# A change to a kernel

A Trainium2 kernel in Tile for eight cores. Each change is traced through the code before it is run; then its result is given, and at the end why.

## The inputs

From the reference program:

~~~python
kernel_name = 'mk_recurrent_d1_jaxref_r8_281d79'
~~~

The reference program's inputs, by name, type and shape, before any split over the cores:

~~~text
L0_attn_x: bfloat16 [16, 256, 128]
L0_attn_Wq: bfloat16 [128, 128]
L0_attn_Aq: bfloat16 [128, 8]
L0_attn_Bq: bfloat16 [8, 128]
L0_attn_Wk: bfloat16 [128, 128]
L0_attn_Ak: bfloat16 [128, 8]
L0_attn_Bk: bfloat16 [8, 128]
L0_attn_Wv: bfloat16 [128, 128]
L0_attn_Av: bfloat16 [128, 8]
L0_attn_Bv: bfloat16 [8, 128]
L0_attn_Wp: bfloat16 [128, 128]
L0_ffn_W1: bfloat16 [8, 128, 512]
L0_ffn_b1: bfloat16 [8, 512]
L0_ffn_W2: bfloat16 [8, 512, 128]
L0_ffn_b2: bfloat16 [8, 128]
L0_ffn_Wr: bfloat16 [128, 8]
L0_ffn_br: bfloat16 [8]
~~~

## The kernel

This version passes the check below.

~~~python
import contextlib
import numpy as np
import ml_dtypes
import concourse.bass as bass
import concourse.tile as tile
from concourse import mybir
from concourse.libnrt import PhysicalAddress, get_dma_mask_from_physical, logical_to_physical_core_id
BF = mybir.dt.bfloat16
F16 = mybir.dt.float16
F32 = mybir.dt.float32
ACTF = mybir.ActivationFunctionType
OP = mybir.AluOpType
AX = mybir.AxisListType
NEG = -1.0e30
MROW = 11
MSC = 64.0
CAP = 128
def input_shard_spec():
    return {"L0_attn_x": (("core_a", "core_b", "hbm"), None, None)}
def _bc(ap, axis, n):
    shape = list(ap.shape)
    shape[axis] = n
    return ap.broadcast_to(shape)
def _consts():
    ident = np.eye(128)
    k = np.arange(32)[:, None]
    c = np.arange(32)[None, :]
    u = np.arange(224)[None, :]
    tri1 = np.where((c > k) | (k == 31), NEG, 0.0)
    win1 = np.where(k == 31, u < 96, (u - 96 == k)).astype(np.float64)
    tri2 = np.where((k > c) | (k == 0), NEG, 0.0)
    win2 = np.where(k == 0, u >= 128, (u - 96 == k)).astype(np.float64)
    mc = np.tile(np.concatenate([tri1, tri2, win1, win2], axis=1), (4, 1))
    jt = np.zeros((128, 256))
    for p in range(128):
        if p % 32 in (8, 9, 10):
            jt[p] = np.arange(256)
        if p % 32 == MROW:
            jt[p] = MSC
    start = 2.0 ** (-(2.0 ** (-(4 - 3))))
    slopes = [np.float32(start * start**i) for i in range(16)]
    al = np.zeros((128, 4), np.float32)
    for g in range(4):
        for r in range(4):
            s = np.float32(slopes[4 * g + r])
            for k in range(3):
                part = np.float32(s.astype(ml_dtypes.bfloat16))
                al[32 * r + 8 + k, g] = -part
                s = np.float32(s - part)
    rank = np.tile(8.0 - np.arange(8), (128, 1))
    base = np.tile(float(CAP) * np.arange(8), (128, 1))
    before = np.arange(128)[:, None] < np.arange(128)[None, :]
    p = np.arange(128)[:, None]
    slot = np.concatenate([p + CAP * np.arange(8), CAP * p, CAP * p + CAP, 0 * p + CAP * np.arange(9)], axis=1)
    return (
        np.concatenate([ident, al, rank, base], axis=1).astype(ml_dtypes.bfloat16),
        np.concatenate([jt, mc, before], axis=1).astype(ml_dtypes.bfloat16),
        np.arange(8 * CAP)[None, :].astype(np.float16),
        slot.astype(np.float32),
    )
def kernel(tc, ins, outs):
    nc = tc.nc
    x_d = ins["L0_attn_x"]
    out = outs[0]
    ca_np, cb_np, ci_np, cs_np = _consts()
    ca_d = nc.inline_tensor(ca_np, name="ca")
    cb_d = nc.inline_tensor(cb_np, name="cb")
    ci_d = nc.inline_tensor(ci_np, name="ci")
    cs_d = nc.inline_tensor(cs_np, name="cs")
    with (
        tc.sbuf_pool(name="s", bufs=1) as s,
        tc.sbuf_pool(name="w", bufs=2) as w,
        tc.psum_pool(name="pa", bufs=2) as pa,
        tc.psum_pool(name="pf", bufs=1) as pf,
        tc.psum_pool(name="pg", bufs=1) as pg,
        tc.psum_pool(name="py", bufs=1) as py,
        tc.psum_pool(name="pm", bufs=1) as pm,
    ):
        x = s.tile([128, 2, 2, 128], BF, name="x")
        ca = s.tile([128, 148], BF, name="ca")
        cb = s.tile([128, 896], BF, name="cb")
        ci = s.tile([128, 8 * CAP], F16, name="ci")
        cs = s.tile([128, 19], F32, name="cs")
        la = s.tile([128, 3, 32], BF, name="la")
        lb = s.tile([128, 128], BF, name="lb")
        wqkv = s.tile([128, 3, 128], BF, name="wqkv")
        wp = s.tile([128, 128], BF, name="wp")
        wr = s.tile([128, 8], BF, name="wr")
        br = s.tile([128, 8], BF, name="br")
        b1 = s.tile([128, 512], BF, name="b1")
        cst = s.tile([128, 128], BF, name="cst")
        nots = s.tile([128, 512], F16, name="nots")
        w1 = s.tile([128, 8, 512], BF, name="w1")
        w2 = s.tile([128, 8, 4, 128], BF, name="w2")
        nc.vector.memset(la[:], 0.0)
        with tc.manual_schedule(engines={mybir.EngineType.SP, mybir.EngineType.Activation}):
            nc.sync.dma_start(out=x[:], in_=x_d[:, :, :].rearrange("b (p c) d -> p b c d", c=2))
            tiny = s.tile([128, 4], F32, name="tiny")
            tiny3 = s.tile([128, 4], F32, name="tiny3")
            nc.vector.memset(tiny[:], 1.0)
            nc.scalar.activation(tiny3[:], tiny[:], ACTF.Exp)
            nc.sync.dma_start(out=ca[:], in_=ca_d[:, :])
            for i, n in enumerate("qkv"):
                (nc.scalar, nc.scalar, nc.sync)[i].dma_start(out=la[:, i, 0:8], in_=ins["L0_attn_A" + n][:, :])
                nc.gpsimd.dma_start(out=lb[32 * i : 32 * i + 8, :], in_=ins["L0_attn_B" + n][:, :])
            for i, n in enumerate("qkv"):
                (nc.scalar, nc.sync, nc.sync)[i].dma_start(out=wqkv[:, i], in_=ins["L0_attn_W" + n][:, :])
            nc.sync.dma_start(out=wr[:], in_=ins["L0_ffn_Wr"][:, :])
            nc.sync.dma_start(out=cb[:], in_=cb_d[:, :])
            nc.sync.dma_start(out=br[:], in_=_bc(ins["L0_ffn_br"][:].unsqueeze(0), 0, 128))
            nc.sync.dma_start(out=ci[:], in_=_bc(ci_d[:, :], 0, 128))
            nc.sync.dma_start(out=cs[:], in_=cs_d[:, :])
            nc.sync.dma_start(out=wp[:], in_=ins["L0_attn_Wp"][:, :])
            for h in range(2):
                es = slice(4 * h, 4 * h + 4)
                nc.sync.dma_start(out=w1[:, es], in_=ins["L0_ffn_W1"][es].rearrange("e d h -> d e h"))
                nc.sync.dma_start(out=w2[:, es], in_=ins["L0_ffn_W2"][es].rearrange("e (p c) d -> p e c d", c=4))
        ident = ca[:, 0:128]
        alb = ca[:, 128:132]
        rank = ca[:, 132:140]
        base = ca[:, 140:148]
        before = cb[:, 768:896]
        jt = cb[:, 0:256]
        tri = cb[:, 256:320].rearrange("p (m c) -> p m c", m=2)
        win = cb[:, 320:768].rearrange("p (m u) -> p m u", m=2)
        mhalf = s.tile([128, 4], F32, name="mhalf")
        wz = s.tile([128, 512], BF, name="wz")
        ones = s.tile([128, 128], BF, name="ones")
        every = [s.tile([128, 7, 256], BF, name=f"every{b}") for b in range(2)]
        nc.vector.memset(wz[:], 0.0)
        nc.gpsimd.memset(mhalf[:], -0.5)
        tiny2 = s.tile([128, 4], F32, name="tiny2")
        nc.gpsimd.tensor_tensor(tiny2[:], mhalf[:], mhalf[:], OP.mult)
        psel = s.tile([128, 16, 32], BF, name="psel")
        nc.vector.memset(psel[:], 0.0)
        nc.vector.memset(ones[:], 1.0)
        nc.vector.memset(every[0][:], 0.0)
        nc.vector.memset(every[1][:, 3:7], 0.0)
        nc.gpsimd.tensor_copy(psel[:, :, 0:8], ident.rearrange("p (h d) -> p h d", d=8))
        psel = psel[:].rearrange("p h d -> p (h d)")
        nm = [s.tile([128, 128], BF, name=f"nm{i}") for i in range(2)]
        v1 = s.tile([128, 4, 16, 9], F16, name="v1")
        pz = py.tile([128, 512], F32, name="pz", tag="y")
        def pre(n):
            for _ in range(n):
                nc.tensor.matmul(pz[:], wz[:, 0:128], wz[:], start=True, stop=True)
        pre(6)
        al = s.tile([128, 4], F32, name="al")
        st = s.tile([128, 4, 6], F32, name="st")
        mv = s.tile([128, 4, 2], F32, name="mv")
        ve = s.tile([128, 4], F32, name="ve")
        rstd = s.tile([128, 4], F32, name="rstd")
        xn = s.tile([128, 4, 128], F16, name="xn")
        xc = x[:].rearrange("p b c d -> p (b c) d")
        aT = s.tile([96, 128], BF, name="aT")
        xT = s.tile([128, 4, 128], BF, name="xT")
        we = s.tile([128, 3, 128], F16, name="we")
        wqT = s.tile([128, 512], F16, name="wqT")
        wkT = s.tile([128, 512], F16, name="wkT")
        wvT = s.tile([128, 128], F16, name="wvT")
        xnT = s.tile([128, 2, 256], F16, name="xnT")
        xnT2 = xnT[:].rearrange("d b t -> d (b t)")
        wpT = s.tile([128, 128], BF, name="wpT")
        mcs = s.tile([128, 4, 8], F32, name="mcs")
        lgc = s.tile([128, 4, 8], F32, name="lgc")
        lmx = s.tile([128, 4], F32, name="lmx")
        eqm = s.tile([128, 4, 8], F32, name="eqm")
        idx = s.tile([128, 4], BF, name="idx")
        oh = s.tile([128, 4, 8], BF, name="oh")
        pc = s.tile([128, 4, 8], F32, name="pc")
        sid = s.tile([128, 4], F32, name="sid")
        sidh = s.tile([128, 4], F16, name="sidh")
        sidb = s.tile([128, 512], F16, name="sidb")
        flag = s.tile([128, 1], mybir.dt.int32, name="flag")
        qT = [s.tile([128, 2, 256], F16, name=f"qT{g}") for g in range(4)]
        kT = [s.tile([128, 2, 256], F16, name=f"kT{g}") for g in range(4)]
        with tc.manual_schedule(
            engines={mybir.EngineType.PE, mybir.EngineType.DVE, mybir.EngineType.Activation, mybir.EngineType.Pool}
        ):
            for c in range(4):
                nc.vector.bn_stats(st[:, c], xc[:, c])
            for c in range(4):
                nc.vector.bn_aggr(mv[:, c], st[:, c])
            nc.vector.tensor_scalar(ve[:], mv[:, :, 1], 1e-5, None, OP.add)
            nc.gpsimd.tensor_tensor(rstd[:], ve[:], mhalf[:], OP.pow)
            nc.vector.tensor_copy(al[:], alb)
            paT = pf.tile([96, 128], BF, name="paT", tag="f")
            nc.tensor.transpose(paT[:], la[:].rearrange("p n r -> p (n r)"), ident)
            nc.scalar.activation(aT[:], paT[:], ACTF.Copy, scale=2.0)
            pt = pg.tile([128, 4, 128], BF, name="pt", tag="g")
            for c in range(4):
                nc.tensor.transpose(pt[:, c], xc[:, c], ident)
            nc.scalar.copy(xT[:], pt[:])
            pab = pa.tile([128, 2, 512], F32, name="pab", tag="a")
            pav = pm.tile([128, 128], F32, name="pav", tag="m")
            for i in range(3):
                dst = pab[:, i, 0:128] if i < 2 else pav[:]
                nc.tensor.matmul(dst, aT[32 * i : 32 * i + 8, :], lb[32 * i : 32 * i + 8, :], start=True, stop=True)
            pre(2)
            nc.vector.tensor_tensor(we[:, 0:2], pab[:, :, 0:128], wqkv[:, 0:2], OP.add)
            pwq = pf.tile([128, 512], F32, name="pwq", tag="f")
            nc.tensor.matmul(pwq[:], we[:, 0], psel, start=True, stop=True)
            pwk = pg.tile([128, 512], F32, name="pwk", tag="g")
            nc.tensor.matmul(pwk[:], we[:, 1], psel, start=True, stop=True)
            prl = pa.tile([128, 2, 512], F32, name="prl", tag="a")
            rl = prl[:, 0, 0:40].rearrange("p (n e) -> p n e", e=8)
            for c in range(4):
                nc.tensor.matmul(rl[:, c], xT[:, c], wr[:], start=True, stop=True)
            nc.tensor.matmul(rl[:, 4], ones[:], wr[:], start=True, stop=True)
            nc.vector.tensor_tensor(mcs[:], _bc(mv[:, :, 0:1], 2, 8), _bc(rl[:, 4:5], 1, 4), OP.mult)
            for c in range(4):
                nc.vector.tensor_scalar(xn[:, c], xc[:, c], mv[:, c, 0:1], rstd[:, c : c + 1], OP.subtract, OP.mult)
            nc.vector.tensor_tensor(lgc[:], rl[:, 0:4], mcs[:], OP.subtract)
            nc.vector.tensor_tensor(we[:, 2], pav[:], wqkv[:, 2], OP.add)
            ptn0 = py.tile([128, 2, 128], F32, name="ptn0", tag="y")
            ptn1 = pm.tile([128, 2, 128], F32, name="ptn1", tag="m")
            for c in range(2):
                nc.tensor.matmul(ptn0[:, c], xn[:, c], ident, start=True, stop=True)
            nc.tensor.matmul(ptn1[:, 1], xn[:, 3], ident, start=True, stop=True)
            nc.tensor.matmul(ptn1[:, 0], xn[:, 2], ident, start=True, stop=True)
            nc.scalar.activation(wqT[:], pwq[:], ACTF.Copy, scale=1.0 / np.sqrt(8.0))
            nc.scalar.copy(wkT[:], pwk[:])
            nc.scalar.copy(xnT[:, 0].rearrange("d (p c) -> d p c", c=2), ptn0[:].rearrange("d c p -> d p c"))
            nc.vector.tensor_copy(xnT[:, 1].rearrange("d (p c) -> d p c", c=2), ptn1[:].rearrange("d c p -> d p c"))
            nc.vector.tensor_tensor(lgc[:], lgc[:], _bc(rstd[:].unsqueeze(2), 2, 8), OP.mult)
            nc.vector.tensor_tensor(lgc[:], lgc[:], _bc(br[:].unsqueeze(1), 1, 4), OP.add)
            nc.vector.tensor_reduce(lmx[:], lgc[:], axis=AX.X, op=OP.max)
            nc.gpsimd.memset(v1[:], 1.0)
            nc.gpsimd.memset(every[1][:, 0:3], 0.0)
            for i in range(2):
                nc.gpsimd.memset(nm[i][:], 0.0)
            nc.gpsimd.memset(b1[:], 0.0)
            nc.gpsimd.memset(cst[:], 0.0)
            nc.gpsimd.memset(nots[:], 1.0)
            def qk(g, bq, bk):
                pq = bq[0].tile([128, 512], F32, name="pq", tag=bq[1])
                pk = bk[0].tile([128, 512], F32, name="pk", tag=bk[1])
                nc.tensor.matmul(pq[:], wqT[:, g * 128 : g * 128 + 128], xnT2, start=True, stop=True)
                nc.tensor.matmul(pk[:], wkT[:, g * 128 : g * 128 + 128], xnT2, start=True, stop=g == 0)
                if g > 0:
                    nc.tensor.matmul(pk[:], ident, _bc(jt.unsqueeze(1), 1, 2), start=False, stop=True)
                nc.scalar.activation(
                    qT[g][:].rearrange("p b t -> p (b t)"), pq[:], ACTF.Identity, bias=al[:, g : g + 1]
                )
                return pk
            def kadd(g, pk):
                pkv = pk[:].rearrange("p (b t) -> p b t", b=2)
                if g == 0:
                    nc.vector.tensor_tensor(kT[g][:], pkv, _bc(jt.unsqueeze(1), 1, 2), OP.add)
                elif g < 3:
                    nc.scalar.copy(kT[g][:], pkv)
                else:
                    nc.vector.tensor_copy(kT[g][:], pkv)
            rankb = _bc(rank.unsqueeze(1), 1, 4)
            kadd(0, qk(0, (pf, "f"), (pg, "g")))
            nc.vector.tensor_tensor(eqm[:], lgc[:], _bc(lmx[:].unsqueeze(2), 2, 8), OP.is_equal)
            nc.vector.tensor_tensor(eqm[:], eqm[:], rankb, OP.mult)
            nc.vector.tensor_reduce(idx[:], eqm[:], axis=AX.X, op=OP.max)
            nc.vector.tensor_tensor(oh[:], rankb, _bc(idx[:].unsqueeze(2), 2, 8), OP.is_equal)
            pk1 = qk(1, (py, "y"), (pm, "m"))
            pwv = pa.tile([128, 2, 512], F32, name="pwv", tag="a")
            nc.tensor.matmul(pwv[:, 0, 0:128], we[:, 2], ident, start=True, stop=True)
            pwp = pwv[:, 1, 64:128].bitcast(BF)
            nc.tensor.transpose(pwp, wp[:], ident)
            nc.scalar.copy(wvT[:], pwv[:, 0, 0:128])
            nc.scalar.activation(wpT[:], pwp, ACTF.Copy, scale=0.5)
            kadd(1, pk1)
        nc.sync.dma_start(out=b1[0:8], in_=ins["L0_ffn_b1"][:, :])
        nc.sync.dma_start(out=cst[32:40], in_=ins["L0_ffn_b2"][:, :])
        sel = s.tile([128, 4, 8 * CAP], F16, name="sel")
        selT = s.tile([128, 8, 512], F16, name="selT")
        xg = s.tile([128, 8 * CAP], F16, name="xg")
        Y = s.tile([128, 8, 128], BF, name="Y")
        yacc = {}
        b1v = b1[:].rearrange("e (p c) -> e p c", c=4)
        def positions():
            pp = pf.tile([128, 5, 8], F32, name="pp", tag="f")
            nc.tensor.matmul(pp[:, 0:4], before, oh[:], start=True, stop=False, skip_group_check=True)
            for k in range(1, 5):
                nc.tensor.matmul(pp[:, k:5], ones[:], oh[:, 0 : 5 - k], start=False, stop=k == 4, skip_group_check=True)
            return pp
        def slots(pp):
            nc.vector.scalar_tensor_tensor(
                pc[:], pp[:, 0:4], CAP - 1.0, _bc(base.unsqueeze(1), 1, 4), OP.min, OP.add
            )
            nc.vector.tensor_reduce(flag[:], pp[:, 4], axis=AX.X, op=OP.max)
            nc.vector.tensor_tensor(pc[:], pc[:], oh[:], OP.mult)
        def slot_ids():
            nc.vector.tensor_reduce(sid[:], pc[:], axis=AX.X, op=OP.add)
            nc.vector.tensor_copy(sidh[:], sid[:])
        def bcast_slots():
            ps = pf.tile([128, 2, 2, 128], F32, name="psid", tag="f")
            for c in range(4):
                nc.tensor.matmul(
                    ps[:, c // 2, c % 2], _bc(sidh[:, c : c + 1], 1, 128), ident, start=True, stop=True
                )
            nc.scalar.copy(sidb[:].rearrange("d (b p c) -> d b c p", b=2, c=2), ps[:])
        def vproj():
            ps = pg.tile([128, 4, 128], F32, name="pv", tag="g")
            for c in range(4):
                nc.tensor.matmul(ps[:, c], xnT2[:, c * 128 : c * 128 + 128], wvT[:], start=True, stop=True)
            nc.scalar.copy(v1[:, :, :, 0:8], ps[:].rearrange("p c (h d) -> p c h d", d=8))
        def select(c):
            nc.vector.tensor_scalar(sel[:, c], ci[:], sid[:, c : c + 1], None, OP.is_equal)
        def selectT(eng, e):
            eng.tensor_scalar(selT[:, e], sidb[:], cs[:, e : e + 1], None, OP.is_equal)
        def absent():
            lt = w.tile([8, 512], F16, name="lt", bufs=1)
            nc.gpsimd.tensor_scalar(lt[:], sidb[0:8], cs[0:8, 8:9], None, OP.is_lt)
            nc.gpsimd.tensor_scalar(nots[0:8], sidb[0:8], cs[0:8, 9:10], None, OP.is_ge)
            nc.gpsimd.tensor_tensor(nots[0:8], nots[0:8], lt[:], OP.add)
        def gather(h):
            ps = (pf, pg)[h].tile([128, 512], F32, name="pxg", tag="fg"[h])
            cols = slice(512 * h, 512 * h + 512)
            for c in range(4):
                nc.tensor.matmul(ps[:], xn[:, c], sel[:, c, cols], start=c == 0, stop=c == 3)
            if h == 0:
                nc.scalar.copy(xg[:, cols], ps[:])
            else:
                nc.vector.tensor_copy(xg[:, cols], ps[:])
        hs = {}
        def up(e, act):
            ps = pf.tile([128, 4, 128], F32, name="ph", tag="f")
            w1v = w1[:, e].rearrange("d (p c) -> d p c", c=4)
            for c in range(4):
                nc.tensor.matmul(ps[:, c], w1v[:, :, c], xg[:, CAP * e : CAP * e + CAP], start=True, stop=False)
                nc.tensor.matmul(ps[:, c], b1v[:, :, c], _bc(ident[:, e : e + 1], 1, CAP), start=False, stop=True)
            h = w.tile([128, 4, 128], BF, name="h", bufs=3)
            if act:
                nc.scalar.activation(h[:], ps[:], ACTF.Relu)
            else:
                nc.vector.tensor_scalar(h[:], ps[:], 0.0, None, OP.max)
            hs[e] = h
        def down(e):
            q, i = divmod(e, 4)
            if i == 0:
                yacc["g"] = pg.tile([128, 4, 128], F32, name="pY", tag="g")
            ps = yacc["g"]
            for c in range(4):
                nc.tensor.matmul(ps[:, i], hs[e][:, c], w2[:, e, c], start=c == 0, stop=c == 3)
            if i == 3:
                nc.vector.tensor_copy(Y[:, 4 * q : 4 * q + 4], ps[:])
                nc.sync.dma_start(out=cst[4 * q : 4 * q + 4], in_=Y[CAP - 1 : CAP, 4 * q : 4 * q + 4])
        def unsort(e):
            if e == 0:
                yacc["y"] = py.tile([128, 512], F32, name="yT", tag="y")
            nc.tensor.matmul(yacc["y"][:], Y[:, e], selT[:, e], start=e == 0, stop=False)
        def consts():
            nc.tensor.matmul(yacc["y"][:], cst[:], nots[:], start=False, stop=True)
        def dense():
            yT = yacc["y"]
            nc.tensor.matmul(yT[:], wz[:, 0:128], wz[:], start=True, stop=False)
            with tc.For_i(0, 8) as e:
                ge = w.tile([128, 512], F16, name="ge", bufs=1)
                xm = w.tile([128, 512], F16, name="xm", bufs=1)
                lo, hi = cs[:, bass.ds(e + 10, 1)], cs[:, bass.ds(e + 11, 1)]
                nc.vector.tensor_scalar(ge[:], sidb[:], lo, None, OP.is_ge)
                nc.vector.scalar_tensor_tensor(ge[:], sidb[:], hi, ge[:], OP.is_lt, OP.mult)
                nc.vector.tensor_tensor(xm[:], ge[:], xnT2, OP.mult)
                w1v = w1[:, bass.ds(e, 1)].rearrange("d o (p c) -> d (o p) c", c=4)
                for c in range(4):
                    ps = pf.tile([128, 512], F32, name="phd", tag="f")
                    nc.tensor.matmul(ps[:], w1v[:, :, c], xm[:], start=True, stop=False)
                    nc.tensor.matmul(ps[:], b1v[:, :, c], _bc(ident[:, bass.ds(e, 1)], 1, 512), start=False, stop=True)
                    h = w.tile([128, 512], BF, name="hd", bufs=2)
                    nc.scalar.activation(h[:], ps[:], ACTF.Relu)
                    w2v = w2[:, bass.ds(e, 1), c].rearrange("d o p -> d (o p)")
                    nc.tensor.matmul(yT[:], w2v, h[:], start=False, stop=False, skip_group_check=True)
            nc.tensor.matmul(yT[:], cst[32:40], _bc(ones[32:40, 0:1], 1, 512), start=False, stop=True)
        mx = [s.tile([128, 4, 4, 3], F32, name=f"mx{b}") for b in range(2)]
        def rows(n):
            b, g, rr = n // 8, (n // 2) % 4, n % 2
            return b, g, rr
        def masks(S, k, r, m):
            rg = slice(32 * r, 32 * r + 32)
            for blk in range(4):
                dg = S[:, k].rearrange("p (n c) -> p n c", c=128)[:, 0:4:2, 32 * blk : 32 * blk + 32]
                yield dg, win[rg, m, 96 - 32 * blk : 224 - 32 * blk], _bc(tri[rg, m : m + 1], 1, 2)
        def s1(n):
            b, g, rr = rows(n)
            S = pa.tile([128, 2, 512], F32, name="S", tag="a")
            ops = []
            for k in range(2):
                r = 2 * rr + k
                q = qT[g][32 * r : 32 * r + MROW, b]
                kk = kT[g][32 * r : 32 * r + MROW, b]
                ops.append([
                    (S[:, k, 128:384], q[:, 128:256], kk[:, 0:256]),
                    (S[:, k, 0:128], q[:, 0:128], kk[:, 0:128]),
                    *masks(S, k, r, 0),
                ])
            return S, ops
        def emit(lists):
            for t, step in enumerate(zip(*lists)):
                for dst, lh, rh in step:
                    nc.tensor.matmul(dst, lh, rh, start=t == 0, stop=t == len(lists[0]) - 1, skip_group_check=True)
        def rowmax(n, S):
            b, g, rr = rows(n)
            nc.vector.tensor_reduce(
                mx[b][:, g, 2 * rr : 2 * rr + 2, :],
                S[:, :, 0:384].rearrange("p k (n c) -> p k n c", c=128),
                axis=AX.X,
                op=OP.max,
            )
        def fold(n):
            b, g, rr = rows(n)
            m = mx[b][:, g, 2 * rr : 2 * rr + 2]
            t = nm[n % 2]
            nc.vector.tensor_copy(t[:, 0:2], m[:, :, 0])
            nc.vector.tensor_tensor(t[:, 2:4], m[:, :, 1], m[:, :, 2], OP.max)
        mts = {}
        NDMA = 14
        sel4 = s.tile([128, 4], F16, name="sel4")
        nc.gpsimd.tensor_scalar(sel4[:], ident[:, 0:4], MSC, None, OP.mult)
        def fold_b(n):
            b, g, rr = rows(n)
            if "m" not in yacc:
                yacc["m"] = pm.tile([128, 512], F32, name="mall", tag="m")
            ps = yacc["m"][:, 384:448].bitcast(BF)
            nc.tensor.transpose(ps, nm[n % 2][:], ident)
            mt = w.tile([128, 128], F16, name="mT", bufs=4)
            nc.scalar.activation(mt[:], ps, ACTF.Copy, scale=-1.0 / MSC)
            if n < NDMA:
                p0 = 64 * rr + MROW
                for q in range(2):
                    nc.sync.dma_start(
                        out=qT[g][p0 : p0 + 33 : 32, b, 128 * q : 128 * q + 128], in_=mt[2 * q : 2 * q + 2, :]
                    )
            else:
                mts[n] = mt
        o = s.tile([128, 2, 2, 128], BF, name="o")
        oT = s.tile([128, 2, 256], BF, name="oT")
        pend = {}
        po = {}
        def s2(n):
            b, g, rr = rows(n)
            S = pa.tile([128, 2, 512], F32, name="S", tag="a")
            hi = MROW + 1 if n < NDMA else MROW
            ops = []
            for k in range(2):
                r = 2 * rr + k
                q = qT[g][32 * r : 32 * r + hi, b]
                kk = kT[g][32 * r : 32 * r + hi, b]
                ops.append([
                    (S[:, k, 0:256], kk[:, 0:128], q[:, 0:256]),
                    (S[:, k, 256:384], kk[:, 128:256], q[:, 128:256]),
                    *masks(S, k, r, 1),
                ])
            return S, ops
        def submax(n, S):
            if n >= NDMA:
                for k in range(2):
                    for blk in range(3):
                        c = k if blk == 0 else 2 + k
                        nc.tensor.matmul(
                            S[:, k, 128 * blk : 128 * blk + 128],
                            _bc(sel4[:, c : c + 1], 1, 128),
                            mts[n][:],
                            start=False,
                            stop=False,
                            skip_group_check=True,
                        )
        def probs(n, S):
            P = w.tile([128, 2, 384], F16, name="P", bufs=3)
            nc.scalar.activation(P[:], S[:, :, 0:384], ACTF.Exp)
            pend[n] = P
        def pv(n):
            b, g, rr = rows(n)
            P = pend.pop(n)
            if n % 8 == 0:
                po[b] = yacc["m"][:, 0:288].rearrange("p (q h d) -> p q h d", q=2, h=16)
            p = po[b]
            for k in range(2):
                hh = 4 * g + 2 * rr + k
                nc.tensor.matmul(p[:, 0, hh], P[:, k, 0:128], v1[:, 2 * b, hh], start=True, stop=True, skip_group_check=True)
                nc.tensor.matmul(p[:, 1, hh], P[:, k, 128:256], v1[:, 2 * b, hh], start=True, stop=False, skip_group_check=True)
                nc.tensor.matmul(p[:, 1, hh], P[:, k, 256:384], v1[:, 2 * b + 1, hh], start=False, stop=True, skip_group_check=True)
        def norm(b, h0, h1):
            p = po[b][:, :, h0:h1]
            rc = w.tile([128, 2, 16], F32, name="rc")
            r = rc[:, :, 0 : h1 - h0]
            nc.vector.reciprocal(r, p[:, :, :, 8])
            nc.vector.tensor_tensor(
                o[:, b].rearrange("p q (h d) -> p q h d", d=8)[:, :, h0:h1],
                p[:, :, :, 0:8],
                _bc(r.unsqueeze(3), 3, 8),
                OP.mult,
            )
        def norm_b(b):
            pt = (pf, pg)[b].tile([128, 2, 128], BF, name="poT", tag="fg"[b])
            for qb in range(2):
                nc.tensor.transpose(pt[:, qb], o[:, b, qb], ident)
            nc.vector.tensor_copy(oT[:, b], pt[:].rearrange("d q t -> d (q t)"))
        th = s.tile([128, 512], F32, name="th")
        gT = s.tile([128, 2, 256], BF, name="gT")
        gt = s.tile([128, 2, 2, 128], BF, name="gt")
        def gate():
            yT = yacc["y"]
            nc.scalar.activation(th[:], yT[:], ACTF.Tanh, scale=0.5)
            nc.vector.scalar_tensor_tensor(gT[:].rearrange("d b t -> d (b t)"), th[:], 1.0, yT[:], OP.add, OP.mult)
        def gate_b():
            pt = pg.tile([128, 2, 2, 128], BF, name="pgt", tag="g")
            for b in range(2):
                gv = gT[:, b].rearrange("d (p c) -> d p c", c=2)
                for c in range(2):
                    nc.tensor.transpose(pt[:, b, c], gv[:, :, c], ident)
            nc.vector.tensor_copy(gt[:], pt[:])
        res = s.tile([128, 2, 2, 128], BF, name="res")
        def final(b):
            ps = pf.tile([128, 2, 128], F32, name="pao", tag="f")
            ov = oT[:, b].rearrange("d (p c) -> d p c", c=2)
            for c in range(2):
                nc.tensor.matmul(ps[:, c], ov[:, :, c], wpT[:], start=True, stop=True)
            t = w.tile([128, 2, 128], BF, name="t")
            nc.vector.tensor_tensor(t[:], ps[:], gt[:, b], OP.mult)
            nc.vector.tensor_tensor(res[:, b], t[:], x[:, b], OP.add)
        def send(cc, b):
            for arm in tc.SwitchCoreId([mybir.EngineType.Pool], n=256):
                base = arm.logical - arm.logical % 8
                rank_ = arm.logical % 8
                phys0 = logical_to_physical_core_id(base, arm.node_id_4) % 128
                if rank_ == 0:
                    inc = 0
                    for r in range(1, 8):
                        ph = logical_to_physical_core_id(base + r, arm.node_id_4) % 128
                        inc += bin(get_dma_mask_from_physical(ph, phys0)).count("1")
                    if b == 0:
                        cc.wait_entry_barrier(synchronizes=[e[:] for e in every])
                    cc.wait_inc(cc.sems[b], inc, acquire=[every[b][:]])
                else:
                    me = int(arm) % 128
                    pa0 = PhysicalAddress.from_phys(phys0)
                    cc.remote_dma(
                        every[b][:, rank_ - 1],
                        res[:, b].rearrange("p c d -> p (c d)"),
                        remote_sem=cc.sems[b],
                        pid=pa0.pnc,
                        routing_id=pa0.rid,
                        dma_engine_mask=get_dma_mask_from_physical(me, phys0),
                    )
        SK = 3
        N = 16
        def warm(n, pool=None):
            tag = "y" if pool is None else "f" if pool is pf else "g"
            pz = (pool or py).tile([128, 512], F32, name="pzw", tag=tag)
            for _ in range(n):
                nc.tensor.matmul(pz[:], wz[:, 0:128], wz[:], start=True, stop=True)
        UNSORT = {10: (0,), 11: (1,), 12: (2, 3), 13: (4, 5), 14: (6, 7)}
        ENG = {mybir.EngineType.PE, mybir.EngineType.DVE, mybir.EngineType.Activation, mybir.EngineType.Pool}
        with tc.collective(replica_groups=[list(range(8))], shared_outs=[e[:] for e in every], sems=2) as cc:
            with contextlib.ExitStack() as part:
                part.enter_context(tc.manual_schedule(engines=ENG))
                for i in range(N):
                    j = i - SK
                    if i == 1:
                        Sa = S_1
                    else:
                        Sa, ops = s1(i)
                        Sb = None
                        if j >= 0:
                            Sb, ops2 = s2(j)
                            ops = ops + ops2
                        emit(ops)
                    if i == 0:
                        S_1, ops = s1(1)
                        emit(ops)
                        pp = positions()
                        warm(3)
                    if i == 2:
                        warm(2)
                    if i == N - 1:
                        probs(j, Sb)
                    if i >= 1:
                        fold_b(i - 1)
                    if i == 1:
                        warm(2)
                    if i == N - 1:
                        warm(3, pf)
                    rowmax(i, Sa)
                    if i == 0:
                        slots(pp)
                    if i == 1:
                        slot_ids()
                        select(0)
                    if i == 2:
                        select(2)
                    fold(i)
                    if 0 <= j < N - 1 - SK:
                        probs(j, Sb)
                    if i == 1:
                        select(1)
                        vproj()
                    if i == 2:
                        select(3)
                        bcast_slots()
                        kadd(2, qk(2, (py, "y"), (pg, "g")))
                        for e in range(8):
                            selectT(nc.gpsimd, e)
                        absent()
                    if i == 3:
                        gather(0)
                        kadd(3, qk(3, (py, "y"), (pg, "g")))
                    if i == 4:
                        gather(1)
                    if i == 8:
                        over = nc.values_load(flag[0:1, 0:1])
                    if 4 <= i < 12:
                        up(i - 4, True)
                    for e in UNSORT.get(i, ()):
                        unsort(e)
                    if 12 < i < N - 1:
                        warm(1, pf)
                    if j - 1 >= 0:
                        pv(j - 1)
                        if j - 1 == 7:
                            norm(0, 0, 16)
                        if j - 1 == 8:
                            norm_b(0)
                    if 5 <= i < 13:
                        down(i - 5)
                    if i == 14:
                        consts()
                        part.close()
                        with tc.If(over >= CAP):
                            dense()
                        part.enter_context(tc.manual_schedule(engines=ENG))
                    if i == 15:
                        gate()
                S14, ops = s2(14)
                emit(ops)
                fold_b(15)
                submax(14, S14)
                probs(14, S14)
                pv(12)
                norm(1, 0, 10)
                warm(1, pf)
                S13, ops = s2(13)
                emit(ops)
                probs(13, S13)
                gate_b()
                S15, ops = s2(15)
                emit(ops)
                submax(15, S15)
                probs(15, S15)
                pv(14)
                final(0)
                pv(13)
                warm(1, pg)
                pv(15)
                norm(1, 10, 16)
                norm_b(1)
                final(1)
            for b in range(2):
                send(cc, b)
        orow = out[:, :, :].rearrange("b (p c) d -> p b (c d)", c=2)
        nc.sync.dma_start(out=orow[:, 0:1], in_=res[:, 0:1].rearrange("p b c d -> p b (c d)"))
        nc.sync.dma_start(out=orow[:, 2:16:2], in_=every[0][:])
        nc.scalar.dma_start(out=orow[:, 1:2], in_=res[:, 1:2].rearrange("p b c d -> p b (c d)"))
        nc.scalar.dma_start(out=orow[:, 3:9:2], in_=every[1][:, 0:3])
        nc.sync.dma_start(out=orow[:, 9:16:2], in_=every[1][:, 3:7])
~~~

## The check

Each version is built for the chip and then run in the instruction-level simulator with its race detector on. The run must end, and the outputs must be finite and agree with the reference within bounds. A version can fail by a data race, a semaphore race, a deadlock, NaN or inf, wrong values, a read of memory that it has not written, or a refusal by the build. The simulator fills memory that was never written with NaN and refuses most reads of bytes that still belong to an earlier tile. Tile gives a tile its slot at its first write; tiles of one tag take their slots in the order in which the code first writes them, while other ready work may be reordered; a deadlock over slots is found when the kernel is built.

## Change 1, to the kernel above

~~~diff
--- before.py
+++ after.py
@@ -99,12 +99,17 @@
             tiny3 = s.tile([128, 4], F32, name="tiny3")
             nc.vector.memset(tiny[:], 1.0)
             nc.scalar.activation(tiny3[:], tiny[:], ACTF.Exp)
-            nc.sync.dma_start(out=ca[:], in_=ca_d[:, :])
+            A = [ins["L0_attn_A" + n] for n in "qkv"]
+            W = [ins["L0_attn_W" + n] for n in "qkv"]
+            nc.sync.dma_start(out=la[:, 0, 0:8], in_=A[0][:, :])
+            nc.scalar.dma_start(out=la[:, 2, 0:8], in_=A[2][:, :])
+            nc.sync.dma_start(out=la[:, 1, 0:8], in_=A[1][:, :])
+            nc.scalar.dma_start(out=ca[:], in_=ca_d[:, :])
+            nc.sync.dma_start(out=wqkv[:, 0], in_=W[0][:, :])
+            nc.sync.dma_start(out=wqkv[:, 1], in_=W[1][:, :])
+            nc.scalar.dma_start(out=wqkv[:, 2], in_=W[2][:, :])
             for i, n in enumerate("qkv"):
-                (nc.scalar, nc.scalar, nc.sync)[i].dma_start(out=la[:, i, 0:8], in_=ins["L0_attn_A" + n][:, :])
                 nc.gpsimd.dma_start(out=lb[32 * i : 32 * i + 8, :], in_=ins["L0_attn_B" + n][:, :])
-            for i, n in enumerate("qkv"):
-                (nc.scalar, nc.sync, nc.sync)[i].dma_start(out=wqkv[:, i], in_=ins["L0_attn_W" + n][:, :])
             nc.sync.dma_start(out=wr[:], in_=ins["L0_ffn_Wr"][:, :])
             nc.sync.dma_start(out=cb[:], in_=cb_d[:, :])
             nc.sync.dma_start(out=br[:], in_=_bc(ins["L0_ffn_br"][:].unsqueeze(0), 0, 128))
@@ -196,8 +201,9 @@
             for i in range(3):
                 dst = pab[:, i, 0:128] if i < 2 else pav[:]
                 nc.tensor.matmul(dst, aT[32 * i : 32 * i + 8, :], lb[32 * i : 32 * i + 8, :], start=True, stop=True)
-            pre(2)
+            pre(1)
             nc.vector.tensor_tensor(we[:, 0:2], pab[:, :, 0:128], wqkv[:, 0:2], OP.add)
+            nc.vector.tensor_tensor(we[:, 2], pav[:], wqkv[:, 2], OP.add)
             pwq = pf.tile([128, 512], F32, name="pwq", tag="f")
             nc.tensor.matmul(pwq[:], we[:, 0], psel, start=True, stop=True)
             pwk = pg.tile([128, 512], F32, name="pwk", tag="g")
@@ -211,7 +217,6 @@
             for c in range(4):
                 nc.vector.tensor_scalar(xn[:, c], xc[:, c], mv[:, c, 0:1], rstd[:, c : c + 1], OP.subtract, OP.mult)
             nc.vector.tensor_tensor(lgc[:], rl[:, 0:4], mcs[:], OP.subtract)
-            nc.vector.tensor_tensor(we[:, 2], pav[:], wqkv[:, 2], OP.add)
             ptn0 = py.tile([128, 2, 128], F32, name="ptn0", tag="y")
             ptn1 = pm.tile([128, 2, 128], F32, name="ptn1", tag="m")
             for c in range(2):
~~~

### Trace

1. The diff, hunk by hunk.
 - Hunk 1, `A = [...]` and `W = [...]`: two Python lists of DRAM handles, ordered q, k, v.
 - Hunk 1, the DMAs: `ca` moves from SP to Activation. `la[:, 0]` and `la[:, 1]` move to SP, `la[:, 2]` to Activation. `wqkv[:, 0]` and `wqkv[:, 1]` go on SP, `wqkv[:, 2]` on Activation. The `lb` loads stay on gpsimd. SBUF only.
 - Hunk 2: `pre(2)` becomes `pre(1)` (PSUM tile `pz`, tag "y"), and the add into `we[:, 2]` (reads `pav`, tag "m") is placed right after the add into `we[:, 0:2]`.
 - Hunk 3: the old position of that add, after `lgc`, is removed.

2. Are all loads still present, with the right sources? Before, `la[:, i, 0:8]` came from `"L0_attn_A" + n` for i = 0, 1, 2. Now `A[0]` = Aq goes to slot 0, `A[2]` = Av to slot 2, and `A[1]` = Ak to slot 1. For the weights, `W[0]` goes to 0, `W[1]` to 1 and `W[2]` to 2. Six loads before, six after, with the same index on both sides. `lb` keeps rows 0..7, 32..39 and 64..71. `ca[:]` is loaded once, whole: 148 columns, from 128 + 4 + 8 + 8. No buffer loses its writer.

3. Do the new names shadow anything? `A` and `W` are capitals. The pool is `w`, and the later names include `S`, `P`, `N`, `SK` and `Y`. No later line in the listing reads `A` or `W`. The comprehension variable `n` does not leak, and the `lb` loop defines its own `i, n`. Closed by the printed names.

4. Are the DMAs legal on their issuers? Each is a plain copy, BF tile from a DRAM tensor, with no transpose. The form already runs on both issuers: the old loop issued `la` and `wqkv` loads from both `nc.scalar` and `nc.sync`. `ca` is BF in SBUF and `ca_np` ends in `.astype(ml_dtypes.bfloat16)`, so there is no cast, which the Trainium skill's DMA page allows only from GpSimd. The new issuers are therefore acceptable.

5. Can the `la` loads race with the clear? `nc.vector.memset(la[:], 0.0)` writes all 32 columns of each of the three blocks, and the DMAs overwrite columns 0:8. The two queues are different from DVE, so program order alone orders nothing. Tile records write-after-write on the same tile and emits the semaphore, so each `la` load waits for the memset. The three loads touch disjoint blocks. The reader, `nc.tensor.transpose(paT[:], la[:]..., ident)`, takes waits on the memset and on all three loads. Different completion order between SP and Activation does not matter, because the reader waits on completions and not on issue.

6. Can the new queue order form a cycle? SP order: `x`, `la0` (waits for the DVE memset of `la`), `la1`, `wqkv0`, `wqkv1`, `wr`, and the rest. The memset has no input and its tile is fresh, so DVE reaches it without SP. Activation order: `Exp` on `tiny` (waits for the DVE memset of `tiny`), `la2`, `ca`, `wqkv2`, then the copies of the second block, beginning with `aT`. `aT` needs PE's `paT`, which needs `la` and `ca`. `la2` and `ca` are issued ahead of `aT` on the same queue, and `la0` and `la1` are issued on SP, so Activation never stands in front of its own supplier. The Pool copy `psel[:, :, 0:8]` from `ident` and the DVE `al` copy from `alb` also need `ca`. Neither stands in front of `la2` or `ca`, since those wait only on two input-free DVE memsets. The manually ordered DVE block starts with `bn_stats` on `x`, from the head of SP. No cycle.

7. `pre(1)`: does anything depend on the second warm-up matmul? `pz[:]` is written by `pre(6)` and then by `pre`, each with `start=True, stop=True`, and nobody reads it. One write fewer leaves no wait without its increment, since Tile generates the waits from accesses. The next tile in tag "y" is `ptn0`, first written by `nc.tensor.matmul(ptn0[:, c], xn[:, c], ...)` later on the same PE queue. The release of `pz` now depends on a last access that comes earlier, so it is only easier to meet.

8. The moved add: are its inputs written before it? `we[:, 2] = pav + wqkv[:, 2]`. `pav` is written in the i = 2 trip of the loop directly above, by `nc.tensor.matmul(dst, aT[64:72, :], lb[64:72, :], ...)`. At i = 0 and 1, `dst` is `pab[:, 0, 0:128]` and `pab[:, 1, 0:128]`. `wqkv[:, 2]` comes from the Activation DMA of hunk 1. Both producers precede the add in code, and Tile places waits on PE and on the DMA. One operand is PSUM and the other SBUF, so the limit of one PSUM input per VectorE instruction holds. The output is SBUF F16, so the PSUM write-width rule does not apply.

9. Does the DVE order now stall on something behind it? The neighbours are `we[:, 0:2]` before and `mcs` after. The add needs PE's i = 2 matmul, which precedes `pre(1)` and `pwq`. PE waits for `we[:, 0:2]` only at `pwq`, later. The matmul itself needs `aT` and `lb`: `aT` needs `paT`, and `lb` is on gpsimd. On Pool, the `rstd` op needs `ve`, which DVE issues before the adds, so nothing there waits on the moved add. `mcs` then waits for `rl[:, 4]`, which PE issues after `pwk`, and `pwk` needs `we[:, 1]`, already done. The order closes.

10. Slots and banks. `pav` in tag "m" (bufs=1) is followed by `ptn1`, first written on PE after `rl`. That write waits for `pav`'s last reader, the moved add, which now comes sooner on DVE. `ptn1` also needs `xn[:, 3]`, after the add in DVE order. `prl` takes the second slot of "a" beside `pab` (bufs=2), as its order is untouched. PE's `pz`, `pwq`, `pwk` and `prl` make no bank conflict with the add: they live in pools py, pf, pg and pa, separate tiles in separate banks.

11. Who reads `we[:, 2]`? Only `nc.tensor.matmul(pwv[:, 0, 0:128], we[:, 2], ident, ...)`, far later. No write to `we` lies between, so the value is identical. The arithmetic order of every sum is unchanged, so the numbers do not move.

12. Weighing. No fault was met: all loads survive with matching indices, every moved reader follows its writer, and no queue precedes its own supplier. The riskiest new access is the early read of `pav` and `wqkv[:, 2]`. It is closed by the i = 2 matmul directly above it and by `nc.scalar.dma_start(out=wqkv[:, 2], in_=W[2][:, :])`. The forecast is that the version passes.

Verdict before the run: it passes the check (chance of passing: 96 in 100).

### Result

The version passed the check.

## Why change 1 passed

A near version deadlocked:

~~~text
concourse.bass_interp.DeadlockException: Deadlock detected!
Tile ptn1_264 (needed by I-267, InstMatmult from kernel.py::223) is waiting for a slot of tag 'm' of pool 'pm' (bufs=1); all of that tag's slots are held by pav_241.
If the tiles on a line above must be live at the same time, raise bufs= for their tag or give some of them another tag.
Core 0, ins I-268, InstMatmult from kernel.py::224 deadlocked waiting for instruction I-267, InstMatmult from kernel.py::223 to start in instruction I-268
Core 0, ins I-272, InstTensorCopy from kernel.py::228 deadlocked waiting for instruction I-267, InstMatmult from kernel.py::223 to complete in instruction I-272
[cut]
~~~

From that version to this one:

~~~diff
--- before.py
+++ after.py
@@ -204,4 +204,5 @@
             pre(1)
             nc.vector.tensor_tensor(we[:, 0:2], pab[:, :, 0:128], wqkv[:, 0:2], OP.add)
+            nc.vector.tensor_tensor(we[:, 2], pav[:], wqkv[:, 2], OP.add)
             pwq = pf.tile([128, 512], F32, name="pwq", tag="f")
             nc.tensor.matmul(pwq[:], we[:, 0], psel, start=True, stop=True)
@@ -256,5 +257,4 @@
                 else:
                     nc.vector.tensor_copy(kT[g][:], pkv)
-            nc.vector.tensor_tensor(we[:, 2], pav[:], wqkv[:, 2], OP.add)
             rankb = _bc(rank.unsqueeze(1), 1, 4)
             kadd(0, qk(0, (pf, "f"), (pg, "g")))
~~~

The riskiest place is the single slot of tag "m" (`pm`, `bufs=1`), which `pav` and `ptn1` share. `ptn1` cannot be first written until `pav`'s last reader is done, and that reader is `nc.vector.tensor_tensor(we[:, 2], pav[:], wqkv[:, 2], OP.add)`.

In this version the add stands right after the one into `we[:, 0:2]`. That is ahead of the `xn` loop and of the DVE copy of `ptn1` into `xnT[:, 1]`. Its inputs come from the i = 2 matmul just above it and from the Activation load of `wqkv[:, 2]`, so nothing it needs lies behind it.

In the near version the add stood just before `rankb`, behind that copy in the manually scheduled DVE order. I-267 (named as needing `ptn1_264`) waited for the slot held by `pav_241`. I-272, an InstTensorCopy waiting for I-267 to complete, is by its dependence the DVE copy of `ptn1`. The add that would free `pav` sat behind it on DVE, which closes the cycle. The message names the slot, its holder and the waiting copy; the add comes from the diff. I-268, the next PE matmul, only queues behind I-267.

The deciding rule is slot reuse under a fixed engine order, taken from the code and the message.

The trace in hindsight. Step 10 decided the case: it names `pav` and `ptn1` in tag "m" with `bufs=1`, and the wait on "`pav`'s last reader, the moved add, which now comes sooner on DVE". It did not name the copy into `xnT[:, 1]` that must stay behind the add. Step 12 called the early read of `pav` and `wqkv[:, 2]` the riskiest access, while the near version's failure shows the slot release to be the place that breaks. Recounts hold: six loads on each side, 128 + 4 + 8 + 8 = 148 columns, one `pz` matmul fewer. The pass settles, for the simulator, the queue-order questions of steps 6 and 9; a run on a chip is not run.

To carry over. When the last reader of a tile in a `bufs=1` tag is moved under a manual schedule, check that it still precedes, on its own engine, every instruction that waits for the tag's next tile.
